# A change to a kernel

A Trainium2 kernel in raw Bass. Each change is traced through the code before it is run; then its result is given, and at the end why.

## The inputs

From the reference program:

~~~python
kernel_name = 'mk_cond_seq_d1_seqx_r4_0988b1'
~~~

The reference program's inputs, by name, type and shape:

~~~text
x: float32 [8, 512, 256]
itok_B_6_14: int32 [8]
L0_cond_ln_g: float32 [256]
L0_cond_ln_b: float32 [256]
L0_cond_subj_emb: float32 [32, 64]
L0_cond_hyp_w1: float32 [64, 128]
L0_cond_hyp_b1: float32 [128]
L0_cond_hyp_w2: float32 [128, 128]
L0_cond_hyp_b2: float32 [128]
L0_cond_sty_w1: float32 [128, 64]
L0_cond_sty_b1: float32 [64]
L0_cond_sty_w2: float32 [64, 512]
L0_cond_sty_b2: float32 [512]
L0_cond_router_w: float32 [256, 8]
L0_cond_exp_w1: float32 [8, 256, 1024]
L0_cond_exp_b1: float32 [8, 1024]
L0_cond_exp_w2: float32 [8, 1024, 256]
L0_cond_exp_b2: float32 [8, 256]
~~~

## The kernel

This version passes the check below. Parts that the changes do not touch are left out, as marked.

~~~python
from contextlib import ExitStack
import concourse.bass as bass
from concourse import mybir
F32 = mybir.dt.float32
F16 = mybir.dt.float16
I32 = mybir.dt.int32
ALU = mybir.AluOpType
ACT = mybir.ActivationFunctionType
AX_X = mybir.AxisListType.X
P = 128
B, T, D = 8, 512, 256
E, FF = 8, 1024
NSUBJ, SE, SH = 32, 64, 128
N = B * T
KD = D // P
FC = FF // P
JB = T // P
NJ = N // P
NBLK = E * NJ
NH = NBLK // P
TILES = (2 * N + E * (P - 1)) // P
ROWS = N + P + 8
HROW = D + E
WSCALE = 64.0
LN_EPS, T_EPS = 1e-5, 1e-8
UNIT = 2 * FF
UNITS = 2 * E
NSTAGE = 3
VEC_ROWS = 75
V_LNG, V_LNB, V_HB1, V_HB2, V_SB1, V_SB2 = 64, 66, 68, 69, 70, 71
C_ID, C_SLOT, C_NEGT, C_SLOTCOL, C_Q, C_DJ, C_DESC, C_TOK2, C_T128 = 0, 128, 256, 328, 400, 401, 405, 413, 415
C_END = C_T128 + 72
def moe_kernel(nc, x, ids, ln_g, ln_b, subj_emb, hyp_w1, hyp_b1, hyp_w2, hyp_b2, sty_w1, sty_b1,
               sty_w2, sty_b2, router_w, exp_w1, exp_b1, exp_w2, exp_b2, consts, consts16, out):
    h_dram = nc.dram_tensor("h_rows", (ROWS, HROW), F32).ap()
# ... lines 36 to 41 left out
    def w_v(u):
        return (w2_v if u % 2 else w1_v)[u // 2]
    with ExitStack() as ctx:
        def sb(name, shape, dt=F32):
            return ctx.enter_context(nc.sbuf_tensor(name, shape, dt))
        def sem(name):
            return ctx.enter_context(nc.semaphore(name))
# ... lines 49 to 113 left out
        banks = [ctx.enter_context(nc.psum_tensor(f"bank{i}", [P, 512], F32)) for i in range(8)]
# ... lines 115 to 153 left out
        s_et = sem("tile_experts_ready")
        s_step, s_tab, s_tok = sem("slot_steps_ready"), sem("slot_table_done"), sem("slot_tokens_ready")
        s_gh = [sem(f"rows_gathered{i}") for i in range(2)]
        s_gt, s_hi, s_lo = sem("tile_transposed"), sem("tile_hi_ready"), sem("tile_lo_ready")
        s_hm, s_relu, s_split = sem("hidden_products"), sem("hidden_relu"), sem("hidden_split")
        s_ym, s_ys, s_yo = sem("y_products"), sem("y_biased"), sem("y_gated")
        s_gate, s_idx, s_sc = sem("gates_ready"), sem("scatter_index_ready"), sem("y_scattered")
        s_held = [sem("gather_waits_carried"), sem("scatter_waits_carried")]
        s_dv, s_fin = sem("vector_tile_chain"), sem("finished")
        def experts(engine, t):
            return nc.values_load_multi_w_load_instructions(
                epairs[0:1].rearrange("p k n -> p (k n)")[:, bass.ds(2 * t, 4)], engines=[engine.engine], min_val=0, max_val=E - 1,
                skip_runtime_bounds_check_because="counts of 1 to E started experts, less 1")[1]
        block = ctx.enter_context(nc.Block())
        @block.sync
        def _(sp_):
            sp_.dma_start(idcol[:, :], ids.rearrange("(b a) -> b a", a=1)).then_inc(s_ids, 16)
            sp_.dma_start(cst[:, :], consts).then_inc(s_cst, 16)
            sp_.dma_start(c16[:, :], consts16).then_inc(s_cst, 16)
            def load_x(b, par):
                if not (isinstance(b, int) and b < 2):
                    sp_.wait_ge(s_xn, b - 1)
                sp_.dma_start(xs[:, par, :], x_v[bass.ds(b, 1)].rearrange("b p n -> (b p) n")).then_inc(s_x[par], 16)
            load_x(0, 0)
            load_x(1, 1)
            sp_.wait_ge(s_vz, 1)
            sp_.dma_start(vrows[0:64, :], exp_b1.rearrange("e (c p) -> (e c) p", p=P)).then_inc(s_par, 16)
            for at, v in ((V_LNG, ln_g), (V_LNB, ln_b), (V_HB1, hyp_b1), (V_HB2, hyp_b2), (V_SB2, sty_b2)):
                sp_.dma_start(vrows[at:at + v.shape[0] // P, :], v.rearrange("(r p) -> r p", p=P)).then_inc(s_par, 16)
            sp_.dma_start(vrows[V_SB1:V_SB1 + 1, 0:SH // 2], sty_b1.rearrange("(r p) -> r p", r=1)).then_inc(s_par, 16)
            sp_.dma_start(hw1[:, :], hyp_w1).then_inc(s_par, 16)
            sp_.dma_start(hw2[:, :], hyp_w2).then_inc(s_par, 16)
            sp_.dma_start(sw1[:, :], sty_w1).then_inc(s_par, 16)
            sp_.dma_start(sw2[:, :], sty_w2).then_inc(s_par, 16)
            sp_.dma_start(rw[:, :].rearrange("p (k e) -> p k e", k=KD), router_w.rearrange("(k p) e -> p k e", p=P)).then_inc(s_par, 16)
            def load_weights(g, slot):
                if not (isinstance(g, int) and g == 0):
                    sp_.wait_ge(s_wlo[slot], g)
                src = w_v(NSTAGE * g + slot)
                sp_.dma_start(stage[:, slot, :].rearrange("p (a n) -> p a n", a=src.shape[1]), src).then_inc(s_w[slot], 16)
            for slot in range(NSTAGE):
                load_weights(0, slot)
            for g in range(1, B // 2):
                for par in range(2):
                    load_x(2 * g + par, par)
                for slot in range(NSTAGE):
                    load_weights(g, slot)
            for u in range(NSTAGE * (B // 2), UNITS):
                load_weights(u // NSTAGE, u % NSTAGE)
            sp_.dma_start(out[0:N, :], x.rearrange("b t d -> (b t) d")).then_inc(s_init, 16)
            sp_.wait_ge(s_comb, 1)
            for b in range(B):
                sp_.dma_start(comb_v[b], oh1[:, b * JB * E:(b + 1) * JB * E].rearrange("p (j e) -> p j e", e=E)).then_inc(s_combst, 16)
            sp_.wait_ge(s_wlo[1], len(range(1, UNITS, NSTAGE)))
            sp_.dma_start(b2row[:, :], exp_b2.rearrange("e d -> (e d)").partition_broadcast(P)).then_inc(s_b2, 16)
            sp_.wait_ge(s_init, 16)
        @block.gpsimd
        def _(gp):
            gp.memset(vrows[:, :], 0.0).then_inc(s_vz, 1)
            gp.memset(zero[:, :], 0.0).then_inc(s_zero, 1)
            gp.wait_ge(s_ids, 16)
            gp.indirect_dma_start(out=se[:, :], out_offset=None, in_=subj_emb,
                                  in_offset=bass.IndirectOffsetOnAxis(ap=idcol[:, 0:1], axis=0)).then_inc(s_se, 16)
            gp.wait_ge(s_zero, 1)
            gp.dma_start(h_dram[N:N + P, :], zero[:, :]).then_inc(s_spare, 16)
            gp.dma_start(h_dram[N + P:ROWS, :], zero[0:8, :]).then_inc(s_spare, 16)
            gp.dma_start(out[N:N + P, :], zero[:, 0:D]).then_inc(s_spare, 16)
            gp.dma_start(out[N + P:ROWS, :], zero[0:8, 0:D]).then_inc(s_spare, 16)
            def carry(t, kind):
                if not (isinstance(t, int) and t == 0):
                    gp.wait_ge(s_held[kind], t)
                gp.tensor_tensor(held_gp[:, kind:kind + 1], zero[0:1, 0:1], zero[0:1, 0:1], ALU.add).then_inc(s_held[kind], 1)
            def gather(t, par):
                gp.wait_ge(s_tok, t + 1)
                if not (isinstance(t, int) and t < 2):
                    gp.wait_ge(s_gt, t - 1)
                    gp.wait_ge(s_gate, t - 1)
                carry(t, 0)
                gp.indirect_dma_start(out=hg[:, par, :], out_offset=None, in_=h_dram,
                                      in_offset=bass.IndirectOffsetOnAxis(ap=idxg[par][:, 0:1], axis=0)).then_inc(s_gh[par], 16)
            def scatter(t, par):
                if not (isinstance(t, int) and t == 0):
                    gp.wait_ge(s_sc, t * 16)
                gp.tensor_copy(idxs[par][:, :], tok[:, bass.ds(t, 1)]).then_inc(s_idx, 1)
                gp.wait_ge(s_idx, t + 1)
                gp.wait_ge(s_yo, t + 1)
                carry(t, 1)
                gp.indirect_dma_start(out=out, out_offset=bass.IndirectOffsetOnAxis(ap=idxs[par][:, 0:1], axis=0),
                                      in_=yout[:, par, :], in_offset=None, compute_op=ALU.add).then_inc(s_sc, 16)
            gp.wait_ge(s_hst[0], 16 * (B // 2))
            gp.wait_ge(s_hst[1], 16 * (B // 2))
            gp.wait_ge(s_spare, 16 * 4)
            gp.wait_ge(s_combst, 16 * B)
            gp.wait_ge(s_init, 16)
            for t in range(5):
                gather(t, t % 2)
            for t in range(2, 4):
                scatter(t - 2, t % 2)
                gather(t + 3, 1 - t % 2)
            with gp.Fori(4, TILES - 5, 2) as i:
                for par in range(2):
                    scatter(i + par - 2, par)
                    gather(i + par + 3, 1 - par)
            for t in range(TILES - 5, TILES + 2):
                scatter(t - 2, (t - 2) % 2)
                if t + 3 < TILES:
                    gather(t + 3, (t + 3) % 2)
            gp.wait_ge(s_sc, 16 * TILES)
        @block.scalar
        def _(act):
            def style_softplus():
                act.wait_ge(s_small_v, 10)
                nc.scalar.activation(sp[:, 2, :], sp[:, 1, :], ACT.Exp).then_inc(s_small_a, 1)
                act.wait_ge(s_small_v, 11)
                nc.scalar.activation(sp[:, 4, :], sp[:, 3, :], ACT.Ln).then_inc(s_small_a, 1)
            def deviation(b, par):
                act.wait_ge(s_lnv, b + 1)
                nc.scalar.activation(lnv[:, par, 1, :], lnv[:, par, 0, :], ACT.Sqrt).then_inc(s_sd, 1)
            def normalise(b, par):
                act.wait_ge(s_nrm, b + 1)
                if not (isinstance(b, int) and b < 2):
                    act.wait_ge(s_tr, b - 1)
                for j in range(JB):
                    ins = nc.scalar.activation(xn[:, par, j * D:(j + 1) * D], xs[:, par, j * D:(j + 1) * D], ACT.Identity,
                                               bias=lnv[:, par, 3, j:j + 1], scale=lnv[:, par, 2, j:j + 1])
                ins.then_inc(s_xn, 1)
            def affine(b, par):
                act.wait_ge(s_tr, b + 1)
                if not (isinstance(b, int) and b < 2):
                    act.wait_ge(s_h2, b - 1)
                for k in range(KD):
                    ins = nc.scalar.activation(hT[:, par, k * T:(k + 1) * T], bk_T[k][:, :], ACT.Identity,
                                               bias=vcol[:, V_LNB + k:V_LNB + k + 1], scale=vcol[:, V_LNG + k:V_LNG + k + 1])
                ins.then_inc(s_hT, 1)
            def time_deviation(b, par):
                act.wait_ge(s_tst, b + 1)
                nc.scalar.activation(tnv[:, par, 1, :], tnv[:, par, 0, :], ACT.Sqrt).then_inc(s_tsd, 1)
            def rows(b, par):
                act.wait_ge(s_back, b + 1)
                if not (isinstance(b, int) and b < 2):
                    act.wait_ge(s_hst[par], (b - par) * 8)
                for g in range(2):
                    ins = nc.scalar.activation(hrow[:, par, g * 512:(g + 1) * 512], bk_back[g][:, :], ACT.Copy)
                ins.then_inc(s_hrow, 1)
                act.wait_ge(s_hrow, b + 1)
                act.dma_start(h_v[bass.ds(b, 1)].rearrange("b p j d -> (b p) j d"), hrow[:, par, :].rearrange("p (j d) -> p j d", j=JB)).then_inc(s_hst[par], 16)
            def w_hi(g, slot):
                act.wait_ge(s_w[slot], 16 * g + 16)
                nc.scalar.activation(whi[:, bass.ds(g * (NSTAGE * UNIT) + slot * UNIT, UNIT)], stage[:, slot, :],
                                     ACT.Copy, scale=WSCALE).then_inc(s_whi, 1)
            act.wait_ge(s_small_v, 1)
            deviation(0, 0)
            normalise(0, 0)
            deviation(1, 1)
            affine(0, 0)
            normalise(1, 1)
            time_deviation(0, 0)
            style_softplus()
            with act.Fori(1, B // 2) as g:
                for par in range(2):
                    b = g * 2 + par
                    deviation(b, par)
                    affine(b - 1, 1 - par)
                    normalise(b, par)
                    time_deviation(b - 1, 1 - par)
                    w_hi(g - 1, par)
                    rows(b - 2, par)
                w_hi(g - 1, 2)
            affine(B - 1, 1)
            time_deviation(B - 1, 1)
            rows(B - 2, 0)
            rows(B - 1, 1)
            act.wait_ge(s_d, 1)
            nc.scalar.activation(ex[:, :], d1[:, :], ACT.Exp).then_inc(s_exp, 1)
            w_hi(B // 2 - 1, 0)
            w_hi(B // 2 - 1, 1)
            for u in range(NSTAGE * (B // 2 - 1) + 2, UNITS):
                w_hi(u // NSTAGE, u % NSTAGE)
            def relu(t, half, b1_t):
                act.wait_ge(s_hm, 2 * t + half + 1)
                if not (isinstance(t, int) and t == 0):
                    act.wait_ge(s_split, 2 * t + half - 1)
                for c in range(4 * half, 4 * half + 4):
                    ins = nc.scalar.activation(hid32[:, c * P:(c + 1) * P], bk_hid[half][:, (c - 4 * half) * P:(c - 4 * half + 1) * P],
                                               ACT.Relu, bias=vcol[:, bass.ds(b1_t * FC + c, 1)], scale=1.0 / WSCALE)
                ins.then_inc(s_relu, 1)
            def tile_hi(t, par):
                act.wait_ge(s_gt, t + 1)
                if not (isinstance(t, int) and t < 2):
                    act.wait_ge(s_hm, 2 * t - 2)
                nc.scalar.activation(hThi[:, par, :], bk_g[:, 0:D], ACT.Copy).then_inc(s_hi, 1)
            def gate_y(t, par):
                act.wait_ge(s_ys, t + 1)
                act.wait_ge(s_gate, t + 1)
                if not (isinstance(t, int) and t < 2):
                    act.wait_ge(s_sc, t * 16 - 16)
                nc.scalar.activation(yout[:, par, :], ysum[:, par, :], ACT.Copy, scale=gates[:, bass.ds(t, 1)]).then_inc(s_yo, 1)
            act.wait_ge(s_et, 1)
            def step(t, par, e):
                relu(t, 0, e)
                if not (isinstance(t, int) and t + 1 == TILES):
                    tile_hi(t + 1, 1 - par)
                if not (isinstance(t, int) and t < 2):
                    gate_y(t - 2, par)
                relu(t, 1, e)
            tile_hi(0, 0)
            es = experts(act, 2)
            for t in range(4):
                step(t, t % 2, es[t])
            with act.Fori(4, TILES - 1, 2) as i:
                es = experts(act, i)
                for par in range(2):
                    step(i + par, par, es[2 + par])
            step(TILES - 1, 0, experts(act, TILES - 1)[2])
            for t in range(TILES, TILES + 2):
                gate_y(t - 2, t % 2)
        @block.tensor
        def _(pe):
            pe.wait_ge(s_cst, 32)
            pe.wait_ge(s_par, 16 * 12)
            nc.tensor.transpose(bk_small[:, 0:VEC_ROWS], vrows[0:VEC_ROWS, :], ident[0:VEC_ROWS, 0:VEC_ROWS]).then_inc(s_small_pe, 1)
            def transposes(b, par):
                pe.wait_ge(s_xn, b + 1)
                if not (isinstance(b, int) and b == 0):
                    pe.wait_ge(s_hT, b)
                for k in range(KD):
                    for j in range(JB):
                        ins = nc.tensor.transpose(bk_T[k][:, j * P:(j + 1) * P], xn[:, par, j * D + k * P:j * D + (k + 1) * P], ident)
                ins.then_inc(s_tr, 1)
            def back(b, par):
                pe.wait_ge(s_h2, b + 1)
                if not (isinstance(b, int) and b == 0):
                    pe.wait_ge(s_hrow, b)
                for j in range(JB):
                    for k in range(KD):
                        at = (j % 2) * D + k * P
                        ins = nc.tensor.transpose(bk_back[j // 2][:, at:at + P], h2T[:, par, k * T + j * P:k * T + (j + 1) * P], ident)
                ins.then_inc(s_back, 1)
                if not (isinstance(b, int) and b < 2):
                    pe.wait_ge(s_lgc, b - 1)
                for j in range(JB):
                    for k in range(KD):
                        ins = nc.tensor.matmul(bk_log[par][:, j * E:(j + 1) * E], h2T[:, par, k * T + j * P:k * T + (j + 1) * P],
                                               rw[:, k * E:(k + 1) * E], start=(k == 0), stop=(k == KD - 1))
                ins.then_inc(s_log, 1)
            transposes(0, 0)
            transposes(1, 1)
            pe.wait_ge(s_se, 16)
            nc.tensor.transpose(bk_cnt[0:SE, 0:B], se[:, :], ident[0:B, 0:B]).then_inc(s_small_pe, 1)
            pe.wait_ge(s_small_v, 2)
            nc.tensor.matmul(bk_small[:, 0:B], hw1[:, :], sT[0:SE, 0, :], start=True, stop=True).then_inc(s_small_pe, 1)
            pe.wait_ge(s_small_v, 3)
            nc.tensor.matmul(bk_cnt[:, 0:B], hw2[:, :], sT[:, 1, :], start=True, stop=True).then_inc(s_small_pe, 1)
            pe.wait_ge(s_small_v, 4)
            nc.tensor.matmul(bk_small[0:SH // 2, 0:B], sw1[:, :], sT[:, 2, :], start=True, stop=True).then_inc(s_small_pe, 1)
            pe.wait_ge(s_small_v, 5)
            for c in range(4):
                ins = nc.tensor.matmul(bk_cnt[:, c * B:(c + 1) * B], sw2[:, c * P:(c + 1) * P], sT[0:SH // 2, 3, :], start=True, stop=True)
            ins.then_inc(s_small_pe, 1)
            back(0, 0)
            transposes(2, 0)
            back(1, 1)
            with pe.Fori(3, B - 1, 2) as i:
                transposes(i, 1)
                back(i - 1, 0)
                transposes(i + 1, 0)
                back(i, 1)
            transposes(B - 1, 1)
            back(B - 2, 0)
            back(B - 1, 1)
            pe.wait_ge(s_sel, 1)
            nc.tensor.matmul(bk_cnt[:, 0:NBLK], ones16, selh[:, 1:NBLK + 1], start=True, stop=True).then_inc(s_cnt, 1)
            pe.wait_ge(s_ds, 1)
            for h in range(NH):
                ins = nc.tensor.matmul(bk_small[:, h * P:(h + 1) * P], dsel[:, h * P:(h + 1) * P], upto, start=True, stop=True)
            ins.then_inc(s_dp, 1)
            def slot_table(t, par):
                pe.wait_ge(s_step, t + 1)
                if not (isinstance(t, int) and t == 0):
                    pe.wait_ge(s_tok, t)
                for h in range(NH):
                    ins = nc.tensor.matmul(bk_tab[:, 0:P + 2], step16[:, par, h, :], table[:, h, :], start=(h == 0), stop=(h == NH - 1))
                ins.then_inc(s_tab, 1)
            def tile_transpose(t, par):
                if isinstance(t, int):
                    pe.wait_ge(s_gh[par], 16 * (t // 2 + 1))
                else:
                    pe.wait_ge(s_gh[par], (t - par) * 8 + 16)
                if not (isinstance(t, int) and t == 0):
                    pe.wait_ge(s_lo, t)
                for k in range(KD):
                    ins = nc.tensor.transpose(bk_g[:, k * P:(k + 1) * P], hg[:, par, k * P:(k + 1) * P], ident)
                ins.then_inc(s_gt, 1)
            def products(half, t, par, e, ty, par_y, e_y):
                yhalf = 1 - half
                if t is not None:
                    if half == 0:
                        pe.wait_ge(s_hi, t + 1)
                        pe.wait_ge(s_lo, t + 1)
                    if not (isinstance(t, int) and t == 0):
                        pe.wait_ge(s_relu, 2 * t + half - 1)
                if ty is not None:
                    pe.wait_ge(s_split, 2 * ty + yhalf + 1)
                    if yhalf == 0 and not (isinstance(ty, int) and ty < 2):
                        pe.wait_ge(s_ys, ty - 1)
                for i in range(4):
                    if t is not None:
                        c = 4 * half + i
                        o = bk_hid[half][:, i * P:(i + 1) * P]
                        n = 0
                        for w, parts in ((whi, (hThi, hTlo)), (wlo, (hThi,))):
                            for k in range(KD):
                                lhs = w[:, bass.ds(e * (2 * UNIT) + k * FF + c * P, P)]
                                for h in parts:
                                    hid_ins = nc.tensor.matmul(o, lhs, h[:, par, k * P:(k + 1) * P], start=(n == 0), stop=(n == 3 * KD - 1))
                                    n += 1
                    if ty is not None:
                        c = 4 * yhalf + i
                        n = 3 * c
                        for h, ws in ((hidhi, (whi, wlo)), (hidlo, (whi,))):
                            for w in ws:
                                y_ins = nc.tensor.matmul(bk_y[par_y][:, 0:D], h[:, par_y, c * P:(c + 1) * P],
                                                         w[:, bass.ds(e_y * (2 * UNIT) + UNIT + c * D, D)],
                                                         start=(n == 0), stop=(n == 3 * FC - 1))
                                n += 1
                if t is not None:
                    hid_ins.then_inc(s_hm, 1)
                if ty is not None:
                    y_ins.then_inc(s_ym, 1)
            for t in range(3):
                slot_table(t, t % 2)
            pe.wait_ge(s_et, 1)
            pe.wait_ge(s_whi, UNITS)
            for slot in range(NSTAGE):
                pe.wait_ge(s_wlo[slot], len(range(slot, UNITS, NSTAGE)))
            def step(t, par, es):
                def tile(u):
                    return None if isinstance(u, int) and not 0 <= u < TILES else u
                products(0, tile(t), par, es[2], tile(t - 2), par, es[0])
                if tile(t + 1) is not None:
                    tile_transpose(t + 1, 1 - par)
                if tile(t + 3) is not None:
                    slot_table(t + 3, 1 - par)
                products(1, tile(t), par, es[2], tile(t - 1), 1 - par, es[1])
            tile_transpose(0, 0)
            es = experts(pe, 2)
            step(0, 0, [None, None, es[0]])
            step(1, 1, [None, es[0], es[1]])
            step(2, 0, es[0:3])
            step(3, 1, es[1:4])
            with pe.Fori(4, TILES - 3, 2) as i:
                es = experts(pe, i)
                for par in range(2):
                    step(i + par, par, es[par:par + 3])
            for t in range(TILES - 3, TILES, 2):
                es = experts(pe, t)
                for par in range(2):
                    step(t + par, par, es[par:par + 3])
            products(0, None, 0, None, TILES - 1, 0, es[2])
        @block.vector
        def _(ve):
            links = [0]
            def link(ins):
                links[0] += 1
                ins.then_inc(s_v, 1)
                ve.wait_ge(s_v, links[0])
            V = nc.vector
            link(V.memset(selh[:, 0:1], 0.0))
            link(V.memset(start[:, 0:1], 0.0))
            ve.wait_ge(s_small_pe, 1)
            V.tensor_copy(vcol[:, :], bk_small[:, 0:VEC_ROWS]).then_inc(s_small_v, 1)
            gam_v = gam[:, :].rearrange("p (k b) -> p b k", k=KD)
            bet_v = bet[:, :].rearrange("p (k b) -> p b k", k=KD)
            s_vb = s_dv
            def token_stats(b, par, at):
                if isinstance(b, int):
                    ve.wait_ge(s_x[par], b // 2 * 16 + 16)
                else:
                    ve.wait_ge(s_x[par], (b - par) * 8 + 16)
                for j in range(JB):
# ... lines 534 to 542 left out
            def token_norm(b, par, at):
                ve.wait_ge(s_sd, b + 1)
                V.reciprocal(lnv[:, par, 2, :], lnv[:, par, 1, :]).then_inc(s_vb, 1)
                ve.wait_ge(s_vb, at + 1)
                V.scalar_tensor_tensor(out=lnv[:, par, 3, :], in0=mv[:, par, :, 0], scalar=-1.0, in1=lnv[:, par, 2, :],
                                       op0=ALU.mult, op1=ALU.mult).then_inc(s_nrm, 1)
            def time_stats(b, par, at):
                ve.wait_ge(s_hT, b + 1)
                for k in range(KD):
                    ins = V.bn_stats(tns[:, k, :], hT[:, par, k * T:(k + 1) * T])
                ins.then_inc(s_vb, 1)
                ve.wait_ge(s_vb, at + 1)
                ve.memset(held_ve[:, :], 0.0)
                for k in range(KD):
                    ins = V.bn_aggr(tmv[:, par, k, :], tns[:, k, :])
                ins.then_inc(s_vb, 1)
                ve.wait_ge(s_vb, at + 2)
                V.tensor_scalar(tnv[:, par, 0, :], tmv[:, par, :, 1], T_EPS, None, ALU.add).then_inc(s_tst, 1)
            def modulate(b, par, at):
# ... lines 562 to 571 left out
                ve.wait_ge(s_vb, at + 4)
                if not (isinstance(b, int) and b < 2):
                    ve.wait_ge(s_log, b - 1)
                for k in range(KD):
# ... lines 576 to 578 left out
            def copy_logits(b, par):
                ve.wait_ge(s_log, b + 1)
                V.tensor_copy(lg[:, bass.ds(b * JB * E, JB * E)], bk_log[par][:, 0:JB * E]).then_inc(s_lgc, 1)
            L = 9
# ... lines 583 to 616 left out
            def w_lo(g, slot):
                at = g * (NSTAGE * UNIT) + slot * UNIT
                ve.wait_ge(s_whi, g * NSTAGE + slot + 1)
                V.scalar_tensor_tensor(out=wlo[:, bass.ds(at, UNIT)], in0=stage[:, slot, :], scalar=WSCALE,
                                       in1=whi[:, bass.ds(at, UNIT)], op0=ALU.mult, op1=ALU.subtract).then_inc(s_wlo[slot], 1)
            def batch(b, par, at):
                token_stats(b, par, at)
                modulate(b - 2, par, at + 2)
                token_norm(b, par, at + 6)
                time_stats(b - 1, 1 - par, at + 7)
                copy_logits(b - 2, par)
# ... lines 628 to 637 left out
            at = (B - 2) * L + 8
            modulate(B - 2, 0, at)
            time_stats(B - 1, 1, at + 4)
            modulate(B - 1, 1, at + 6)
            copy_logits(B - 2, 0)
            copy_logits(B - 1, 1)
            vb_end = at + 10
            def by_expert(a):
                return a.rearrange("p (j e) -> p j e", e=E)
            def over(a):
                return a.unsqueeze(2).broadcast_to([P, NJ, E])
            desc_b = desc.unsqueeze(1).broadcast_to([P, NJ, E])
            lg3, d13, d23, ex3, oh13, tm3 = (by_expert(a[:, :]) for a in (lg, d1, d2, ex, oh1, tm))
            ve.wait_ge(s_lgc, B)
            link(V.memset(ones[:, :], 1.0))
            link(V.tensor_reduce(m8[:, 0, :], lg3, AX_X, ALU.max))
            V.tensor_tensor(d13, lg3, over(m8[:, 0, :]), ALU.subtract).then_inc(s_d, 1)
            ve.wait_ge(s_d, 1)
            link(V.scalar_tensor_tensor(out=tm3, in0=d13, scalar=0.0, in1=desc_b, op0=ALU.is_ge, op1=ALU.mult))
            link(V.tensor_reduce(m8[:, 1, :], tm3, AX_X, ALU.max))
            link(V.tensor_tensor(oh13, desc_b, over(m8[:, 1, :]), ALU.is_equal))
            link(V.scalar_tensor_tensor(out=d2[:, :], in0=oh1[:, :], scalar=-3e38, in1=d1[:, :], op0=ALU.mult, op1=ALU.add))
            link(V.tensor_reduce(m8[:, 2, :], d23, AX_X, ALU.max))
            link(V.tensor_tensor(tm3, d23, over(m8[:, 2, :]), ALU.is_ge))
            link(V.tensor_tensor(d23, tm3, desc_b, ALU.mult))
            link(V.tensor_reduce(m8[:, 3, :], d23, AX_X, ALU.max))
            link(V.tensor_tensor(tm3, desc_b, over(m8[:, 3, :]), ALU.is_equal))
            link(V.tensor_tensor(d2[:, :], tm[:, :], oh1[:, :], ALU.add))
            V.tensor_copy(selh[:, 1:NBLK + 1].rearrange("p (e j) -> p j e", e=E), d23).then_inc(s_sel, 1)
            ve.wait_ge(s_sel, 1)
            V.tensor_tensor(dsel[:, :], selh[:, 1:NBLK + 1], selh[:, 0:NBLK], ALU.subtract).then_inc(s_ds, 1)
            ve.wait_ge(s_cnt, 1)
            cnt = bk_cnt[:, 0:NBLK]
            link(V.tensor_tensor_scan(csum[:, :], ones[:, :], cnt, 0.0, ALU.mult, ALU.add))
            link(V.tensor_reduce(ne[:, 0, :], cnt.rearrange("p (e j) -> p e j", e=E), AX_X, ALU.add))
            link(V.tensor_scalar(nei[:, 0, :], ne[:, 0, :], float(P - 1), None, ALU.add))
            link(V.tensor_single_scalar(nei[:, 1, :], nei[:, 0, :], -P, ALU.bitwise_and))
            link(V.tensor_copy(ne[:, 1, :], nei[:, 1, :]))
            link(V.tensor_tensor_scan(ne[:, 2, :], ones[:, 0:E], ne[:, 1, :], 0.0, ALU.mult, ALU.add))
            link(V.tensor_tensor(ne[:, 3, :], ne[:, 2, :], ne[:, 1, :], ALU.subtract))
            link(V.tensor_tensor(ne[:, 4, :], csum[:, :].rearrange("p (e j) -> p e j", e=E)[:, :, NJ - 1], ne[:, 0, :], ALU.subtract))
            link(V.tensor_tensor(ne[:, 5, :], ne[:, 3, :], ne[:, 4, :], ALU.subtract))
            link(V.tensor_tensor(dstart[:, :], csum[:, :], cnt, ALU.subtract))
            link(V.tensor_tensor(start[:, 1:NBLK + 1].rearrange("p (e j) -> p e j", e=E), dstart[:, :].rearrange("p (e j) -> p e j", e=E),
                                 ne[:, 5, :].unsqueeze(2).broadcast_to([P, E, NJ]), ALU.add))
            link(V.tensor_tensor(dstart[:, :], start[:, 1:NBLK + 1], start[:, 0:NBLK], ALU.subtract))
            for h in range(NH):
                V.tensor_tensor_reduce(tm[:, 0:P], start[:, 1 + h * P:1 + (h + 1) * P], ident, 1.0, 0.0, ALU.mult, ALU.add,
                                       stcol[:, h:h + 1])
                ins = V.tensor_tensor_reduce(tm[:, P:2 * P], dstart[:, h * P:(h + 1) * P], ident, 1.0, 0.0, ALU.mult, ALU.add,
                                             stcol[:, NH + h:NH + h + 1])
                link(ins)
            ve.wait_ge(s_dp, 1)
            for h in range(NH):
                V.tensor_scalar(table[:, h, 0:P], bk_small[:, h * P:(h + 1) * P], stcol[:, NH + h:NH + h + 1], None, ALU.add)
                link(V.tensor_copy(table[:, h, P:P + 2], cst[:, C_DJ + 2 * h:C_DJ + 2 * h + 2]))
            t128 = cst[:, C_T128:C_T128 + 72].unsqueeze(2).broadcast_to([P, 72, E])
            ge3 = ge[:, :].rearrange("p (t e) -> p t e", e=E)
            ve.wait_ge(s_hst[0], 16 * (B // 2))
            link(V.tensor_tensor(ge3, t128, ne[:, 3, :].unsqueeze(1).broadcast_to([P, 72, E]), ALU.is_ge))
            link(V.tensor_reduce(tm[:, 0:72], ge3, AX_X, ALU.add))
            link(V.tensor_scalar(etile[:, :], tm[:, 0:72], -1.0, None, ALU.add))
            link(V.memset(epairs[:, 0, :], 0))
            pairs = etile[:, :].rearrange("p (k n) -> p k n", n=2)
            V.tensor_copy(epairs[:, 1:36, 0:2], pairs[:, 0:35, :])
            V.tensor_copy(epairs[:, :, 2:4], pairs).then_inc(s_et, 1)
            def slot_steps(t, par):
                if not (isinstance(t, int) and t < 2):
                    ve.wait_ge(s_tab, t - 1)
                for h in range(NH):
                    ins = V.tensor_scalar(step16[:, par, h, :], slotrow, stcol[:, h:h + 1], cst[:, bass.ds(t + C_NEGT, 1)],
                                          ALU.subtract, ALU.is_ge)
                ins.then_inc(s_step, 1)
            def tokens_compare(t, par):
                ve.wait_ge(s_tab, t + 1)
                V.tensor_scalar(junk, bk_tab[:, 0:P], cst[:, bass.ds(t + C_SLOTCOL, 1)], None, ALU.is_le).then_inc(s_dv, 1)
                V.tensor_tensor_reduce(rj[:, :], bk_tab[:, P:P + 2], cst[:, C_TOK2:C_TOK2 + 2], 1.0, 0.0,
                                       ALU.mult, ALU.add, rt[:, par, 1:2]).then_inc(s_dv, 1)
            def tokens_count(par, done):
                ve.wait_ge(s_dv, done)
                V.tensor_reduce(rt[:, par, 0:1], junk, AX_X, ALU.add).then_inc(s_dv, 1)
            def tokens_place(par, done):
                ve.wait_ge(s_dv, done)
                V.tensor_scalar(rt[:, par, 2:3], rt[:, par, 0:1], float(P), qcol, ALU.is_ge, ALU.mult)
                V.scalar_tensor_tensor(out=rt[:, par, 3:4], in0=rt[:, par, 0:1], scalar=float(JB), in1=rt[:, par, 1:2],
                                       op0=ALU.mult, op1=ALU.add).then_inc(s_dv, 1)
            def tokens_index(t, par, done):
                if not (isinstance(t, int) and t < 2):
                    ve.wait_ge(s_gh[par], t // 2 * 16 if isinstance(t, int) else (t - par) * 8)
                ve.wait_ge(s_dv, done)
                V.tensor_tensor(idxg[par][:, :], rt[:, par, 2:3], rt[:, par, 3:4], ALU.add)
                V.tensor_tensor(tok[:, bass.ds(t, 1)], rt[:, par, 2:3], rt[:, par, 3:4], ALU.add).then_inc(s_tok, 1)
            def gate(t, par, e):
                if isinstance(t, int):
                    ve.wait_ge(s_gh[par], 16 * (t // 2 + 1))
                else:
                    ve.wait_ge(s_gh[par], (t - par) * 8 + 16)
                V.tensor_copy(gates[:, bass.ds(t, 1)], hg[:, par, bass.ds(e + D, 1)]).then_inc(s_gate, 1)
            def tile_lo(t, par):
                ve.wait_ge(s_hi, t + 1)
                V.tensor_tensor(hTlo[:, par, :], bk_g[:, 0:D], hThi[:, par, :], ALU.subtract).then_inc(s_lo, 1)
            def split_hi(t, par, half):
                ve.wait_ge(s_relu, 2 * t + half + 1)
                if not (isinstance(t, int) and t < 2):
                    ve.wait_ge(s_ym, 2 * t + half - 3)
                a, b = half * 512, half * 512 + 512
                V.tensor_copy(hidhi[:, par, a:b], hid32[:, a:b]).then_inc(s_dv, 1)
            def split_lo(par, half, done):
                a, b = half * 512, half * 512 + 512
                ve.wait_ge(s_dv, done)
                V.tensor_tensor(hidlo[:, par, a:b], hid32[:, a:b], hidhi[:, par, a:b], ALU.subtract).then_inc(s_split, 1)
            def bias_y(t, par, e):
                ve.wait_ge(s_ym, 2 * t + 2)
                if not (isinstance(t, int) and t < 2):
                    ve.wait_ge(s_yo, t - 1)
                V.scalar_tensor_tensor(out=ysum[:, par, :], in0=bk_y[par][:, 0:D], scalar=1.0 / WSCALE,
                                       in1=b2row[:, bass.ds(e * D, D)], op0=ALU.mult, op1=ALU.add).then_inc(s_ys, 1)
            ve.wait_ge(s_exp, 1)
            link(V.tensor_reduce(m8[:, 4, :], ex3, AX_X, ALU.add))
            link(V.reciprocal(m8[:, 5, :], m8[:, 4, :]))
            link(V.tensor_tensor(ex3, ex3, over(m8[:, 5, :]), ALU.mult))
            link(V.tensor_tensor(tm[:, :], ex[:, :], d2[:, :], ALU.mult))
            link(V.tensor_reduce(m8[:, 6, :], tm3, AX_X, ALU.add))
            link(V.reciprocal(m8[:, 7, :], m8[:, 6, :]))
            V.tensor_tensor(oh13, tm3, over(m8[:, 7, :]), ALU.mult).then_inc(s_comb, 1)
            for u in range(NSTAGE * (B // 2 - 1), UNITS):
                w_lo(u // NSTAGE, u % NSTAGE)
            at = vb_end
            slot_steps(0, 0)
            slot_steps(1, 1)
            for t in range(3):
                tokens_compare(t, t % 2)
                tokens_count(t % 2, at + 2)
                tokens_place(t % 2, at + 3)
                tokens_index(t, t % 2, at + 4)
                at += 4
                if t < 2:
                    slot_steps(t + 2, t % 2)
            tile_lo(0, 0)
            ve.wait_ge(s_b2, 16)
            def step(t, par, at, e, e_y):
                def tile(u):
                    return not isinstance(u, int) or 0 <= u < TILES
                other, tokens = 1 - par, tile(t + 3)
                gate(t, par, e)
                if tile(t - 2):
                    bias_y(t - 2, par, e_y)
                if tile(t + 4):
                    slot_steps(t + 4, par)
                split_hi(t, par, 0)
                if tokens:
                    tokens_compare(t + 3, other)
                split_lo(par, 0, at + 1)
                if tile(t + 1):
                    tile_lo(t + 1, other)
                n = 1
                if tokens:
                    tokens_count(other, at + 3)
                    n = 4
                split_hi(t, par, 1)
                if tokens:
                    tokens_place(other, at + 4)
                split_lo(par, 1, at + n + 1)
                if tokens:
                    tokens_index(t + 3, other, at + 6)
                return 6 if tokens else 2
            base = at
            es = experts(ve, 2)
            LT = step(0, 0, base, es[0], None)
            for t in range(1, 4):
                step(t, t % 2, t * LT + base, es[t], es[t - 2])
            with ve.Fori(4, TILES - 5, 2) as i:
                es = experts(ve, i)
                for par in range(2):
                    step(i + par, par, (i + par) * LT + base, es[2 + par], es[par])
            at = (TILES - 5) * LT + base
            for t in range(TILES - 5, TILES, 2):
                es = experts(ve, t)
                for par in range(2):
                    if t + par < TILES:
                        at += step(t + par, par, at, es[2 + par], es[par])
            bias_y(TILES - 2, 1, es[1])
# ... lines 820 to 842 left out
_INS = ["x", "itok_B_6_14"] + ["L0_cond_" + n for n in (
    "ln_g", "ln_b", "subj_emb", "hyp_w1", "hyp_b1", "hyp_w2", "hyp_b2", "sty_w1", "sty_b1", "sty_w2", "sty_b2",
    "router_w", "exp_w1", "exp_b1", "exp_w2", "exp_b2")]
def kernel(**inputs):
# ... lines 847 to 852 left out
    for name, a in named:
        arrays[f"in_{name}"] = a
        args.append(nc.dram_tensor(f"in_{name}", a.shape, mybir.dt.from_np(a.dtype), kind="ExternalInput").ap())
    args.append(nc.dram_tensor("out_rows", (ROWS, D), F32, kind="ExternalOutput").ap())
# ... lines 857 to 860 left out
~~~

## The check

Each version is built for the chip and then run in the instruction-level simulator with its race detector on. The run must end, and the outputs must be finite and agree with the reference within bounds. A version can fail by a data race, a semaphore race, a deadlock, NaN or inf, wrong values, a read of memory that it has not written, or a refusal by the build. The simulator fills memory that was never written with NaN and refuses most reads of bytes that still belong to an earlier tile.

## Change 1, to the kernel above

~~~diff
--- before.py
+++ after.py
@@ -226,7 +226,6 @@
             def gather(t, par):
                 gp.wait_ge(s_tok, t + 1)
                 if not (isinstance(t, int) and t < 2):
-                    gp.wait_ge(s_gt, t - 1)
                     gp.wait_ge(s_gate, t - 1)
                 carry(t, 0)
                 gp.indirect_dma_start(out=hg[:, par, :], out_offset=None, in_=h_dram,
@@ -331,20 +330,15 @@
                 w_hi(u // NSTAGE, u % NSTAGE)
             def relu(t, half, b1_t):
                 act.wait_ge(s_hm, 2 * t + half + 1)
-                if not (isinstance(t, int) and t == 0):
-                    act.wait_ge(s_split, 2 * t + half - 1)
                 for c in range(4 * half, 4 * half + 4):
                     ins = nc.scalar.activation(hid32[:, c * P:(c + 1) * P], bk_hid[half][:, (c - 4 * half) * P:(c - 4 * half + 1) * P],
                                                ACT.Relu, bias=vcol[:, bass.ds(b1_t * FC + c, 1)], scale=1.0 / WSCALE)
                 ins.then_inc(s_relu, 1)
             def tile_hi(t, par):
                 act.wait_ge(s_gt, t + 1)
-                if not (isinstance(t, int) and t < 2):
-                    act.wait_ge(s_hm, 2 * t - 2)
                 nc.scalar.activation(hThi[:, par, :], bk_g[:, 0:D], ACT.Copy).then_inc(s_hi, 1)
             def gate_y(t, par):
                 act.wait_ge(s_ys, t + 1)
-                act.wait_ge(s_gate, t + 1)
                 if not (isinstance(t, int) and t < 2):
                     act.wait_ge(s_sc, t * 16 - 16)
                 nc.scalar.activation(yout[:, par, :], ysum[:, par, :], ACT.Copy, scale=gates[:, bass.ds(t, 1)]).then_inc(s_yo, 1)
@@ -428,9 +422,10 @@
                 ins = nc.tensor.matmul(bk_small[:, h * P:(h + 1) * P], dsel[:, h * P:(h + 1) * P], upto, start=True, stop=True)
             ins.then_inc(s_dp, 1)
             def slot_table(t, par):
-                pe.wait_ge(s_step, t + 1)
-                if not (isinstance(t, int) and t == 0):
-                    pe.wait_ge(s_tok, t)
+                if isinstance(t, int) and t < 3:
+                    pe.wait_ge(s_step, t + 1)
+                    if t > 0:
+                        pe.wait_ge(s_tok, t)
                 for h in range(NH):
                     ins = nc.tensor.matmul(bk_tab[:, 0:P + 2], step16[:, par, h, :], table[:, h, :], start=(h == 0), stop=(h == NH - 1))
                 ins.then_inc(s_tab, 1)
@@ -439,23 +434,15 @@
                     pe.wait_ge(s_gh[par], 16 * (t // 2 + 1))
                 else:
                     pe.wait_ge(s_gh[par], (t - par) * 8 + 16)
-                if not (isinstance(t, int) and t == 0):
-                    pe.wait_ge(s_lo, t)
                 for k in range(KD):
                     ins = nc.tensor.transpose(bk_g[:, k * P:(k + 1) * P], hg[:, par, k * P:(k + 1) * P], ident)
                 ins.then_inc(s_gt, 1)
             def products(half, t, par, e, ty, par_y, e_y):
                 yhalf = 1 - half
-                if t is not None:
-                    if half == 0:
-                        pe.wait_ge(s_hi, t + 1)
-                        pe.wait_ge(s_lo, t + 1)
-                    if not (isinstance(t, int) and t == 0):
-                        pe.wait_ge(s_relu, 2 * t + half - 1)
-                if ty is not None:
-                    pe.wait_ge(s_split, 2 * ty + yhalf + 1)
-                    if yhalf == 0 and not (isinstance(ty, int) and ty < 2):
-                        pe.wait_ge(s_ys, ty - 1)
+                if t is not None and half == 0:
+                    pe.wait_ge(s_lo, t + 1)
+                if t is None or not (isinstance(t, int) and t == 0):
+                    pe.wait_ge(s_split, 2 * t + half - 1 if t is not None else 2 * ty + yhalf + 1)
                 for i in range(4):
                     if t is not None:
                         c = 4 * half + i
@@ -702,8 +689,6 @@
             V.tensor_copy(epairs[:, 1:36, 0:2], pairs[:, 0:35, :])
             V.tensor_copy(epairs[:, :, 2:4], pairs).then_inc(s_et, 1)
             def slot_steps(t, par):
-                if not (isinstance(t, int) and t < 2):
-                    ve.wait_ge(s_tab, t - 1)
                 for h in range(NH):
                     ins = V.tensor_scalar(step16[:, par, h, :], slotrow, stcol[:, h:h + 1], cst[:, bass.ds(t + C_NEGT, 1)],
                                           ALU.subtract, ALU.is_ge)
@@ -722,24 +707,18 @@
                 V.scalar_tensor_tensor(out=rt[:, par, 3:4], in0=rt[:, par, 0:1], scalar=float(JB), in1=rt[:, par, 1:2],
                                        op0=ALU.mult, op1=ALU.add).then_inc(s_dv, 1)
             def tokens_index(t, par, done):
-                if not (isinstance(t, int) and t < 2):
-                    ve.wait_ge(s_gh[par], t // 2 * 16 if isinstance(t, int) else (t - par) * 8)
+                if isinstance(t, int) and t == 2:
+                    ve.wait_ge(s_gh[par], 16)
                 ve.wait_ge(s_dv, done)
                 V.tensor_tensor(idxg[par][:, :], rt[:, par, 2:3], rt[:, par, 3:4], ALU.add)
                 V.tensor_tensor(tok[:, bass.ds(t, 1)], rt[:, par, 2:3], rt[:, par, 3:4], ALU.add).then_inc(s_tok, 1)
             def gate(t, par, e):
-                if isinstance(t, int):
-                    ve.wait_ge(s_gh[par], 16 * (t // 2 + 1))
-                else:
-                    ve.wait_ge(s_gh[par], (t - par) * 8 + 16)
                 V.tensor_copy(gates[:, bass.ds(t, 1)], hg[:, par, bass.ds(e + D, 1)]).then_inc(s_gate, 1)
             def tile_lo(t, par):
                 ve.wait_ge(s_hi, t + 1)
                 V.tensor_tensor(hTlo[:, par, :], bk_g[:, 0:D], hThi[:, par, :], ALU.subtract).then_inc(s_lo, 1)
             def split_hi(t, par, half):
                 ve.wait_ge(s_relu, 2 * t + half + 1)
-                if not (isinstance(t, int) and t < 2):
-                    ve.wait_ge(s_ym, 2 * t + half - 3)
                 a, b = half * 512, half * 512 + 512
                 V.tensor_copy(hidhi[:, par, a:b], hid32[:, a:b]).then_inc(s_dv, 1)
             def split_lo(par, half, done):
@@ -748,8 +727,6 @@
                 V.tensor_tensor(hidlo[:, par, a:b], hid32[:, a:b], hidhi[:, par, a:b], ALU.subtract).then_inc(s_split, 1)
             def bias_y(t, par, e):
                 ve.wait_ge(s_ym, 2 * t + 2)
-                if not (isinstance(t, int) and t < 2):
-                    ve.wait_ge(s_yo, t - 1)
                 V.scalar_tensor_tensor(out=ysum[:, par, :], in0=bk_y[par][:, 0:D], scalar=1.0 / WSCALE,
                                        in1=b2row[:, bass.ds(e * D, D)], op0=ALU.mult, op1=ALU.add).then_inc(s_ys, 1)
             ve.wait_ge(s_exp, 1)
~~~

### Trace

1. The diff in order.
 - `gather`: drops `s_gt` (buffer `hg`).
 - `relu`: drops `s_split` (`hid32`).
 - `tile_hi`: drops `s_hm` (`hThi`).
 - `gate_y`: drops `s_gate` (`gates`).
 - `slot_table`: waits only for t < 3 (`step16`, `bk_tab`).
 - `tile_transpose`: drops `s_lo` (`bk_g`).
 - `products`: keeps `s_lo` and one `s_split` wait; drops `s_hi`, `s_relu`, `s_ys` (`bk_hid`, `bk_y`, `hidhi`, `hidlo`).
 - `slot_steps`: drops `s_tab`.
 - `tokens_index`: keeps `s_gh` only at t = 2 (`idxg`).
 - `gate`: drops `s_gh` (`hg`).
 - `split_hi`: drops `s_ym` (`hidhi`).
 - `bias_y`: drops `s_yo` (`ysum`).

2. Orders used below. The Trainium skill's PSUM page says the ScalarE and VectorE queues are strict FIFO and matmuls start and complete in program order; engine-attached increments fire on completion. TILES = 9208 // 128 = 71. Vector step u runs gate(u), bias_y(u-2), slot_steps(u+4), split_hi(u,0), tokens_compare(u+3), split_lo(u,0), tile_lo(u+1), tokens_count, split_hi(u,1), tokens_place, split_lo(u,1), tokens_index(u+3). PE step u runs products(0), tile_transpose(u+1), slot_table(u+3), products(1).

3. Can gather(t) overwrite `hg[par]` while tile_transpose(t-2) reads it? It keeps `gp.wait_ge(s_gate, t - 1)`. Gate(t-2) follows tile_lo(t-2), which waits `s_hi` >= t-1, and tile_hi(t-2) waited `s_gt` >= t-1. For t = 2, gate(0) follows the prologue's `tile_lo(0, 0)`. For t = 70, gate(68) follows tile_lo(68) of step 67. The reader is finished. The same chain puts PE's wait on `s_gh[par]` ahead of gather(t)'s increment, so no count is met by a later DMA's partial increments.

4. Does gate(t) read `hg` before its DMA lands? tile_lo(t) stands in vector step t-1 (in the prologue for t = 0). Its chain is `s_hi`, `s_gt`, then PE's full-count `s_gh` wait for tile t. The data has landed for t = 0, 36 and 70.

5. `relu(t, half)` overwrites `hid32`, read by split_lo(t-1, half), whose count is 2(t-1)+half+1 = 2t+half-1. relu waits `s_hm` >= 2t+half+1, raised by products(half, t), and that block now waits `s_split` >= 2t+half-1. For t = 1 the values are 1 and 2; for t = 70 they are 139 and 140. Exact match, carried by PE.

6. tile_hi(t) overwrites `hThi[par]`, last used by products(1, t-2). That is in PE step t-2, ahead of tile_transpose(t) in step t-1, so `s_gt` >= t+1 implies those matmuls ended. tile_lo(t-2) also reads it; PE waited `s_lo` >= t before tile_transpose(t). `hTlo` is written behind `s_hi`, so its old readers are done too.

7. tile_transpose(t) overwrites `bk_g` without `s_lo` >= t. In step t-1, `products(0, t-1)` waits `s_lo` >= t just before it. The first case is tile_transpose(1), after products(0,0) waited for 1; the last is 70, in step 69, after a wait for 70. tile_lo itself waited for tile_hi, so both readers of the bank are out and no bank collision arises.

8. products, half by half.
 - `s_hi` >= t+1: implied by `s_lo` >= t+1.
 - `s_relu` 2t+half-1: split_hi(t-1, half) waited for it before the `s_split` increment now required.
 - `hidhi`/`hidlo` for y: half 0 has ty = t-2, yhalf = 1, needing 2t-2; the wait gives 2t-1. Half 1 has ty = t-1, yhalf = 0, needing 2t-1; the wait gives 2t.
 - `bk_y` start in half 1 needs bias_y(t-3), in vector step t-1 ahead of split_lo(t-1,1). At step 3, `s_split` >= 6 covers bias_y(0).
 - Step 0 has no y tile in either half, so skipping the wait is harmless.
 - Tail t+par = 71: t is None, waits are 140 (ty 69) and 141 (ty 70). Bias_y(68) is in vector step 70 before split_lo(70,0), which makes 141. The final call waits 142 = 2*71.

9. The new `s_split` values are higher than before; can they close a cycle? products(1,t) needs all of vector step t-1 up to split_lo(t-1,1). That needs products(0,t-1) for bias_y(t-3), slot_table(t+2), tile_transpose(t) and products(1,t-1): all PE step t-1. ACT step t-1 needs gate_y(t-3), hence bias_y(t-3) and scatter(t-5). scatter(t-5) needs gate_y(t-5), in ACT step t-3. Before it, GPSIMD has gather(t-1), needing tokens from vector step t-4 and gate(t-3). Nothing reaches back to PE step t. For half 0, split_lo(t-1,0) precedes tile_lo(t), already awaited. No cycle.

10. slot_table(t), t >= 3, in PE step t-3, follows `s_lo` >= t-2, that is tile_lo(t-3) of vector step t-4. In that step slot_steps(t) and both `bk_tab` readers of tokens_compare(t-1) come earlier. For t = 3, tile_lo(0) follows the prologue's slot_steps(3) and tokens_compare(2). For t = 70, PE step 67 waits 68, made in vector step 66, after slot_steps(70) and tokens_compare(69). Prologue t = 0..2 keeps its waits.

11. slot_steps(t) overwrites `step16[par]`, read by slot_table(t-2). tokens_compare(t-2) waited `s_tab` >= t-1: in vector step t-5 for t >= 5, and in the prologue otherwise (slot_steps(2) after compare(0), 3 after compare(1), 4 after compare(2)). Closed.

12. tokens_index(t) overwrites `idxg[par]`, read by gather(t-2). In vector step t-3 tile_lo(t-2) precedes it and implies that gather completed. Step 0: tokens_index(3) follows tile_lo(1). t = 2 runs before tile_lo(0) and keeps `s_gh[0]` >= 16, the old value; gather(2) cannot yet be issued since it needs `s_tok` >= 3.

13. split_hi(t, half) overwrites `hidhi[par]`, read by y block (t-2, half). `s_relu` implies `s_hm` from products(half,t). Block (t-2,0) ran in step t-1 half 1; block (t-2,1) in step t half 0, before products(1,t). The y matmuls interleaved in products(0,t) read columns 512 to 1023, while split_hi(t,0) writes 0 to 511. Disjoint. `hidlo` follows the same order.

14. gate_y(t) reads `gates` column t: bias_y(t) raises `s_ys` in step t+2 or the tail, long after gate(t). bias_y(t) overwrites `ysum[par]`, read by gate_y(t-2) in ACT step t, ahead of relu(t,1). Vector step t's split_hi(t,1) waited `s_relu` >= 2t+2, so it is finished. Bias_y(69) and bias_y(70) need gate_y(67) and gate_y(68), both covered by steps 69 and 70.

15. Bank assignments are in lines left out. First uses in the tile phase keep waits at least as strong: slot_table(0) on `s_step`, transpose(0) on `s_gh`, products(0,0) on `s_lo`, the first `bk_y` block on `s_split` >= 2.

16. Every access that a dropped wait guarded is ordered by a remaining one, assuming the checker follows chains of semaphores and in-order completion, as the passing loops with one increment on the last instruction already require. The riskiest access is slot_table(t + 3) with no wait of its own; `pe.wait_ge(s_lo, t + 1)` in products(0, t) closes it. The forecast is a pass.

Verdict before the run: it passes the check (chance of passing: 93 in 100).

### Result

The version passed the check.

## Why change 1 passed

A near version failed with a data race:

~~~text
RaceCondition: Single-core race (core 0)
READ(idxg0) without proper synchronization with prior op WRITE(idxg0) which is DVE instruction #322, but this READ is only synchronized with DVE instructions through #303.
Prior Instruction I-4325 : DVE TensorTensor wait:S[vector_tile_chain]>=84 out=[dt.int32@idxg0_set:[[1, 128], [1, 1]]] in=[dt.float32@rt_set+2:[[8, 128], [1, 1]], dt.float32@rt_set+3:[[8, 128], [1, 1]]] op=AluOpType.add 
[cut]
~~~

From that version to this one:

~~~diff
--- before.py
+++ after.py
@@ -708,4 +708,6 @@
                                        op0=ALU.mult, op1=ALU.add).then_inc(s_dv, 1)
             def tokens_index(t, par, done):
+                if isinstance(t, int) and t == 2:
+                    ve.wait_ge(s_gh[par], 16)
                 ve.wait_ge(s_dv, done)
                 V.tensor_tensor(idxg[par][:, :], rt[:, par, 2:3], rt[:, par, 3:4], ALU.add)
~~~

Every access that a dropped wait guarded is ordered by the waits of the new version, among them the `s_split` wait in `products`, whose value the change raises. The thinnest place is `tokens_index`, which overwrites `idxg[par]` while the gather two tiles earlier may still read it. For t >= 3 the call stands in vector step t-3, after that step's `tile_lo(t + 1, other)`, that is tile_lo(t-2). That call waits through `s_hi` and `s_gt` for PE's full-count wait on `s_gh` for tile t-2. For t = 2 the call runs in the prologue, before `tile_lo(0, 0)`, so nothing there has waited for gather(0). The kept `ve.wait_ge(s_gh[par], 16)` under `t == 2` closes it.

The near version lacks just those two lines. Its message names a write of idxg0 that waits for `vector_tile_chain` >= 84. The prologue starts at vb_end = 6 * 9 + 8 + 10 = 72; for t = 2, `at` is 80 and `at + 4` is 84. The write is therefore that of tokens_index(2). The unordered read is likely gather(0)'s index read, whose `s_tok` wait covers only tokens_index(0); the message does not name the reader's instruction. The deciding rule, from the message and the code, is that a later write on another engine needs a wait, direct or through a chain of semaphores, that implies the earlier reader's completion.

On a chip. No chip run of this version is shown, and a pass in the simulator leaves that open.

The trace in hindsight. The forecast was right. Step 12 decided it: it singled out t = 2 as running "before tile_lo(0)" with the kept `s_gh[0]` >= 16, exactly what the near version's message shows. The result settles the doubt in step 9 about a cycle from the stronger `s_split` waits, and step 16's assumption that the checker follows chains of semaphores. Step 15 rested on left-out bank assignments, and step 14's bias_y(70) on a call that is not printed. Step 16 ranked `slot_table` as riskiest; the near version shows a failure at `tokens_index` instead, while removing the `s_lo` wait was not run.

To carry over. When a per-tile wait is dropped because a later chain implies it, check the prologue trips separately: a call made before the first link of that chain that overwrites what an earlier DMA may still read, here tokens_index(2) before `tile_lo(0, 0)`, needs another wait, direct or through a chain of semaphores, that implies the earlier DMA's completion.
